# A change to a kernel

A Trainium2 kernel in raw Bass. Each change is traced through the code before it is run; then its result is given, and at the end why.

## The inputs

From the reference program:

~~~python
kernel_name = 'mk_gnn_resnorm_d1_gnn_r64_507f1e'
_drawn_inputs = setup_inputs
def setup_inputs(seed: int=0):
    np.random.seed(seed)
    _w = jnp.asarray
    def _rec_inputs():
        import jax
        import jax.numpy as jnp
        _gk = jax.random.key(seed)
        x = -0.0003713 + 1 * jax.random.normal(jax.random.fold_in(_gk, 1), (50000, 256), jnp.float32)
        src = jax.random.randint(jax.random.fold_in(_gk, 2), (12500,), 0, 50000, jnp.int32)
        dst = jnp.minimum((50000 * jax.random.uniform(jax.random.fold_in(_gk, 3), (12500,)) ** 2.0).astype(jnp.int32), 49999)
        _o = jnp.argsort(dst, stable=True)
        src = src[_o]
        dst = dst[_o]
        edge_type_8 = jax.random.randint(jax.random.fold_in(_gk, 12), (12500,), 0, 8, jnp.int32)
        return (x, src, dst, edge_type_8)
    x, src, dst, edge_type_8 = _rec_inputs()
    def _L0_gnn_setup():
        import jax, jax.numpy as jnp
        import numpy as np
        N_NODES = 50000
        N_EDGES = 12500
        IN_FEAT = 256
        OUT_FEAT = 256
        NUM_RELS = 8
        ALPHA = 0.5
        key = jax.random.key(seed)
        k1, k2, k3, k4, k5, k6 = jax.random.split(key, 6)
        x = jax.random.normal(k1, (N_NODES, IN_FEAT), dtype=jnp.float32)
        edge_index = jax.random.randint(k2, (2, N_EDGES), 0, N_NODES, dtype=jnp.int64)
        edge_type = jax.random.randint(k3, (N_EDGES,), 0, NUM_RELS, dtype=jnp.int64)
        gain = float(np.sqrt(2.0))
        lim_w = gain * float(np.sqrt(6.0 / (IN_FEAT + OUT_FEAT)))
        weight = jax.random.uniform(k4, (NUM_RELS, IN_FEAT, OUT_FEAT), dtype=jnp.float32, minval=-lim_w, maxval=lim_w)
        loop_weight = jax.random.uniform(k5, (IN_FEAT, OUT_FEAT), dtype=jnp.float32, minval=-lim_w, maxval=lim_w)
        h_bias = jnp.zeros((OUT_FEAT,), dtype=jnp.float32)
        return {'edge_index': edge_index, 'x': x, 'edge_type': edge_type, 'weight': weight, 'h_bias': h_bias, 'loop_weight': loop_weight}
    _L0_gnn_all = _L0_gnn_setup()
    _L0_gnn_in = {k: v for k, v in _L0_gnn_all.items() if k in ('weight', 'h_bias', 'loop_weight')}
    del _L0_gnn_all
    return {'x': x, 'src': src, 'dst': dst, 'edge_type_8': edge_type_8, 'L0_gnn_weight': _L0_gnn_in['weight'], 'L0_gnn_h_bias': _L0_gnn_in['h_bias'], 'L0_gnn_loop_weight': _L0_gnn_in['loop_weight']}
def setup_inputs(seed=0):
    import zlib
    import numpy as np
    out = dict(_drawn_inputs(seed))
    spreads = {'L0_gnn_h_bias': (0.0, 0.1)}
    factors = {}
    for name, (base, spread) in spreads.items():
        noise = np.random.default_rng([zlib.crc32(name.encode()), seed]).standard_normal(out[name].shape)
        drawn = base * np.exp(spread * noise) if base else spread * noise
        out[name] = jnp.asarray(drawn.astype(out[name].dtype))
    for name, factor in factors.items():
        out[name] = (out[name] * factor).astype(out[name].dtype)
    return out
~~~

## The kernel

This version passes the check below. Parts that the changes do not touch are left out, as marked.

~~~python
from contextlib import ExitStack
import numpy as np
import concourse.bass as bass
from concourse import mybir
ALU = mybir.AluOpType
ACT = mybir.ActivationFunctionType
F32 = mybir.dt.float32
F32R = mybir.dt.float32r
I32 = mybir.dt.int32
AX_X = mybir.AxisListType.X
P = 128
SKIP = 1 << 20
EPS = 1e-5
RUN = P - 1
XT_RING = 2
Y_RING = 4
BLOCK_RING = 4
LATE = 3
ROWS_RING = 4
FIX_RING = 8
FIRST = 8
DENSE = 4
class Phase:
    def __init__(self, kinds, n, before):
        self.kinds, self.n, self.size = kinds, n, len(kinds)
        self.before = dict(before)
    def after(self):
        return {k: v + self.n * self.kinds.count(k) for k, v in self.before.items()}
class Pair:
    def __init__(self, phases, at, s, j):
        self.phases, self.at, self.s, self.j = phases, at, s, j
        self.phase = phases[at]
        self.kind = self.phase.kinds[j]
        self.looped = not isinstance(s, int)
    def count(self, kinds):
        ph = self.phase
        fixed = sum(ph.before[k] + ph.kinds[:self.j].count(k) for k in kinds)
        per = sum(ph.kinds.count(k) for k in kinds)
        return self.s * per + fixed
    def fixed(self, kinds):
        ph = self.phase
        mine = sum(ph.before[k] + ph.kinds[:self.j].count(k) for k in kinds)
        return mine if self.looped else mine + self.s * sum(ph.kinds.count(k) for k in kinds)
    def turns(self, kinds, ring):
        ph = self.phase
        per = sum(ph.kinds.count(k) for k in kinds)
        if self.looped:
            assert per % ring == 0, (ph.kinds, kinds, ring)
            return self.s * (per // ring) + self.fixed(kinds) // ring
        return self.fixed(kinds) // ring
    def ahead(self, d):
        if self.looped:
            k = self.j + d
            step, j = k // self.phase.size, k % self.phase.size
            return Pair(self.phases, self.at, self.s + step if step else self.s, j)
        at, k = self.at, self.s * self.phase.size + self.j + d
        while k < 0:
            at -= 1
            if at < 0:
                return None
            k += self.phases[at].n * self.phases[at].size
        while k >= self.phases[at].n * self.phases[at].size:
            k -= self.phases[at].n * self.phases[at].size
            at += 1
            if at == len(self.phases):
                return None
        return Pair(self.phases, at, k // self.phases[at].size, k % self.phases[at].size)
def nth(p, kind, n):
    way = 1 if n > 0 else -1
    d = 0
    while n:
        d += way
        q = p.ahead(d)
        if q is None:
            return None
        if q.kind == kind:
            n -= way
    return q
def walk(eng, phases, step):
    for at, ph in enumerate(phases):
        peel = ph.n < 4
        def once(s):
            for j in range(ph.size):
                step(Pair(phases, at, s, j))
# ... lines 85 to 92 left out
def past(eng, sem):
    eng.sem_inc(sem, 1)
def wait(eng, sem, value):
    if isinstance(value, int) and value <= 0:
        return
    eng.wait_ge(sem, value)
def gnn_layernorm_kernel(nc, x, src, dst, rel, weight, bias, loop_weight, out):
    N, D = x.shape
    E = src.shape[0]
    R = weight.shape[0]
    KT = D // P
    C = float(np.float32(0.5) ** np.float32(0.5))
    EC = -(-E // P)
    EROWS, EREST = E // EC, E % EC
    MT = (E + R * (P - 1)) // P
    MPAIRS = -(-MT // 2)
    MTP = 2 * MPAIRS
    FT = -(-E // RUN)
    FPAIRS = -(-FT // 2)
    FTP = 2 * FPAIRS
    BROWS = 4 * P
    BLOCKS = N // BROWS
    LEFT = N - BLOCKS * BROWS
    assert 2 * P < LEFT < 3 * P and KT == 2 and FTP * RUN >= E
    REST = LEFT - 2 * P
    MAIN = 2 * BLOCKS + 2
    first, dense = FIRST, DENSE
    thin = MPAIRS // 8 - dense
    mix_rest = MPAIRS % 8
    fix_rest = FPAIRS % 8
    pause = MAIN - 8 * first - 8 * dense - 16 * thin - 2 * mix_rest - FPAIRS
    assert pause >= 4
    phases, before = [], {"m": 0, "g": 0, "f": 0}
    for kinds, n in (("m" * 8, first), ("gm" * 8, dense), ("gmm" * 8, thin), ("gmm" * mix_rest, 1), ("m" * pause, 1),
                     ("fm" * 8, FPAIRS // 8), ("m" * fix_rest + "f" * fix_rest, 1)):
        if kinds and n:
            phases.append(Phase(kinds, n, before))
            before = phases[-1].after()
    assert before == {"m": MAIN, "g": MPAIRS, "f": FPAIRS}
    FIX_FROM = MAIN - FPAIRS
    BEHIND = 4
    EARLY = FPAIRS - 3
    def written(fixed_main):
        return fixed_main // 2 - 3
    EARLY_ROW, EARLY_STEP = BROWS * written(FIX_FROM + BEHIND) - 3 * BROWS // 4, BROWS // 4
    assert all(EARLY_ROW + EARLY_STEP * i <= BROWS * written(FIX_FROM + i // 2 + BEHIND) for i in range(2 * EARLY))
    SORT_PER = 7
    assert EC % (2 * SORT_PER) == 0
    WINDOWS = 10
    CHUNKS = FTP // WINDOWS
    assert CHUNKS * WINDOWS == FTP and CHUNKS % 2 == 0 and WINDOWS <= 4 * BLOCK_RING
    UNIT = 8
    UNITS = -(-FTP // UNIT)
    KEYS = 1 + UNITS * UNIT * RUN + 1
    MROWS = FTP * RUN + 1
    grouped = nc.dram_tensor("grouped", (P * MTP, 2), I32).ap()
    message_rows = nc.dram_tensor("message_rows", (MROWS, D), F32).ap()
    padded_dst = nc.dram_tensor("padded_dst", (KEYS,), I32).ap()
    with ExitStack() as ctx:
        def sb(name, shape, dt):
            return ctx.enter_context(nc.sbuf_tensor(name, shape, dt))
        def sem(name):
            return ctx.enter_context(nc.semaphore(name))
# ... lines 156 to 158 left out
        w_main = sb("w_main", [P, KT * D], F32)
# ... lines 160 to 163 left out
        xt_high = sb("xt_high", [P, Y_RING, 2 * D], F32R)
        xt_low = sb("xt_low", [P, Y_RING, 2 * D], F32R)
        xt_full = sb("xt_full", [P, Y_RING, 2 * D], F32)
        gathered = sb("gathered", [P, 2 * ROWS_RING, D], F32)
        message_out = sb("message_out", [P, 4, D], F32)
        message_in = sb("message_in", [P, 8, D], F32)
        keys = sb("keys", [P, 2, UNIT * RUN], I32)
        same = sb("same", [P, 4, P], F32)
        ident = sb("ident", [P, P], F32)
        bias_b = sb("bias_b", [P, D], F32)
        list_at = sb("list_at", [P, MTP, 2], I32)
        src_at, edge_at = list_at[:, :, 0], list_at[:, :, 1]
        fix_at = sb("fix_at", [P, FTP], I32)
        src_stage = sb("src_stage", [P, 16], I32)
# ... lines 178 to 202 left out
        at = [0]
        def scratch(n, dt=F32):
            a = work[:, at[0]:at[0] + n]
            at[0] += n
            assert at[0] <= work.shape[1]
            return a if dt == F32 else a.bitcast(dt)
# ... lines 209 to 212 left out
        count, total, prior, tiles_f, incl, start, offset, tot_f = (scratch(R) for _ in range(8))
# ... lines 214 to 217 left out
        upper, ones = scratch(P), scratch(P)
# ... lines 219 to 225 left out
        xt_ps = [ctx.enter_context(nc.psum_tensor(f"xt_ps{i}", [P, 2 * D], F32)) for i in range(XT_RING)]
        y_ps = [ctx.enter_context(nc.psum_tensor(f"y_ps{i}", [P, 2 * D], F32)) for i in range(Y_RING)]
        misc_ps = ctx.enter_context(nc.psum_tensor("misc_ps", [P, 512], F32))
# ... lines 229 to 236 left out
        counts_ready = sem("counts_ready")
        counts_summed = sem("counts_summed")
# ... lines 239 to 252 left out
        low_done = sem("low_done")
# ... lines 254 to 300 left out
        def block_rows(table, b):
            return table[bass.ds(b * BROWS, BROWS), :].rearrange("(p t) d -> p t d", t=4)
        def ln_group(p):
            n = p.fixed("mf")
            return p.turns("mf", 2), (n // 2) % 4, n % 2
        def y_tile(p, t):
            if p.kind == "f":
                return y_fix[:, p.fixed("f") % FIX_RING, t, :]
            m = p.fixed("m")
            return y_out[:, (m // 2) % BLOCK_RING, 2 * (m % 2) + t, :]
        def has_carry(p, t):
            return t == 0 or nth(p, "f", 1) is not None
        def sort_step(p):
            return p.count("m") if p.at == 0 and not p.looped and p.s == 0 else None
        def product_tile(p, t):
            q = p.fixed("mgf")
            if p.kind == "f":
                return y_ps[(q + 2 * t) % Y_RING][:, 0:D]
            return y_ps[q % Y_RING][:, t * D:(t + 1) * D]
# ... lines 320 to 322 left out
        def needs_repair(eng):
            eng.wait_ge(flag_ready, 1)
            return eng.value_load(repair_flag[0:1, 0:1], min_val=0, max_val=1 << 20) > 0
# ... lines 326 to 333 left out
            def load_block(b, slot):
                if isinstance(b, int) and b == BLOCKS:
                    sp.dma_start(x_in[:, slot, 0:2, :], x[b * BROWS:b * BROWS + 2 * P, :].rearrange("(p t) d -> p t d", t=2)).then_inc(x_loaded[slot], 16)
                    sp.dma_start(x_in[0:REST, slot, 2, :], x[N - REST:N, :]).then_inc(x_rest_loaded, 16)
                elif not isinstance(b, int) or b < BLOCKS:
                    sp.dma_start(x_in[:, slot, :, :], block_rows(x, b)).then_inc(x_loaded[slot], 16)
# ... lines 340 to 363 left out
            def load_keys(u, slot):
                sp.dma_start(keys[:, slot, :], padded_dst[bass.ds(u * (UNIT * RUN) + 1, UNIT * RUN)].partition_broadcast(P)).then_inc(keys_loaded[slot], 16)
            for u in range(2):
                load_keys(u, u)
            def load_messages(i, slot):
                for t in range(2):
                    sp.dma_start(message_in[:, 2 * slot + t, :], message_rows[bass.ds((i + t) * RUN, P), :]).then_inc(message_loaded[slot], 16)
            def step(p):
                if p.kind == "f":
                    slot = p.fixed("f") % 4
                    following = p.count("f") + 4
                    if p.looped or following < FPAIRS:
                        sp.wait_ge(product, p.count("mgf") + 1)
                        load_messages(following * 2, slot)
                    if slot == 3:
                        unit = p.turns("f", 4)
                        uslot = (p.fixed("f") // 4) % 2
                        if p.looped or unit + 2 < UNITS:
                            sp.wait_ge(same_built, (unit + 1) * UNIT)
                            load_keys(unit + 2, uslot)
                after_p = p.ahead(5)
                if not p.looped and after_p is not None and after_p.kind == "f" and after_p.count("f") == 0:
                    for i in range(2):
                        sp.wait_ge(scattered[i], 32 * ((MPAIRS + 1 - i) // 2))
                    for f in range(min(4, FPAIRS)):
                        load_messages(2 * f, f)
                if p.kind != "m" or p.fixed("m") % 2 == 0:
                    return
                b, slot = p.turns("m", 2), (p.fixed("m") // 2) % BLOCK_RING
                if p.looped or b + 4 <= BLOCKS:
                    sp.wait_ge(turned, p.count("mgf") + 1)
                    load_block(b + 4, slot)
                if p.looped or b >= LATE:
                    store_block(b - LATE, (slot - LATE) % BLOCK_RING, nth(p, "m", -2 * LATE))
            def store_block(b, slot, ends):
                sp.wait_ge(normed, ends.count("mf") + 1)
                if isinstance(b, int) and b == BLOCKS:
                    sp.dma_start(out[b * BROWS:b * BROWS + 2 * P, :].rearrange("(p t) d -> p t d", t=2), y_out[:, slot, 0:2, :]).then_inc(stored[slot], 16)
                    sp.dma_start(out[N - REST:N, :], y_out[0:REST, slot, 2, :]).then_inc(rest_stored, 16)
                else:
                    sp.dma_start(block_rows(out, b), y_out[:, slot, :, :]).then_inc(stored[slot], 16)
# ... lines 405 to 425 left out
        def _(pool):
# ... lines 427 to 448 left out
            def gather(at_list, column, slot, t):
                nc.gpsimd.indirect_dma_start(gathered[:, 2 * slot + t, :], None, x,
                                             bass.IndirectOffsetOnAxis(ap=at_list[:, column:column + 1], axis=0),
                                             bounds_check=N - 1, oob_is_err=False).then_inc(rows_gathered[slot], 16)
# ... lines 453 to 482 left out
            def write_fixes(at_list, column, slot, t):
                nc.gpsimd.indirect_dma_start(out, bass.IndirectOffsetOnAxis(ap=at_list[:, column:column + 1], axis=0),
                                             y_fix[:, slot, t, :], None,
                                             bounds_check=N - 1, oob_is_err=False).then_inc(fix_scattered[slot], 16)
            def stage(p, kind, width, to, of, lead):
                base = p.count(kind) * 2 + lead
                if not p.looped:
                    skipped, width = max(0, -base), min(width, of.shape[1] - base)
                    if skipped >= width:
                        pool.sem_inc(staged, 1)
                        return
                    base, to = base + skipped, to[:, skipped:width]
                    width -= skipped
                nc.gpsimd.tensor_copy(to, of[:, bass.ds(base, width)]).then_inc(staged, 1)
            def wait_stored(blocks, turns=0):
                for i in range(BLOCK_RING):
                    pool.wait_ge(stored[i], 16 * (turns + (blocks + BLOCK_RING - 1 - i) // BLOCK_RING))
            def step(p):
                if p.kind == "m":
                    return
                if p.kind == "g":
                    slot, out_slot = p.fixed("g") % ROWS_RING, p.fixed("g") % 2
                    column = 2 * (p.fixed("g") % 8)
                    if column % 8 == 0:
                        stage(p, "g", 8, src_stage[:, column:column + 8], src_at, 2 * ROWS_RING)
                        stage(p, "g", 8, edge_stage[:, column:column + 8], edge_at, 0)
                        pool.wait_ge(staged, 2 * p.turns("g", 4) + 3)
                        past(pool, pool_past)
                    pool.wait_ge(turned, p.count("mgf") + 1)
                    if p.looped or p.count("g") + ROWS_RING < MPAIRS:
                        past(pool, pool_past)
                        for t in range(2):
                            gather(src_stage, column + t, slot, t)
                    else:
                        f = p.count("g") + ROWS_RING - MPAIRS
                        nc.gpsimd.memset(gathered[0:1, 2 * slot:2 * slot + 2, :], 0.0).then_inc(corner_zero, 1)
                        pool.wait_ge(corner_zero, f + 2)
                        pool.wait_ge(fix_lists_ready, 2)
                        for t in range(2):
                            gather(fix_at, 2 * f + t, slot, t)
                    pool.wait_ge(message_moved, p.count("g") + 1)
                    past(pool, pool_past)
                    for t in range(2):
                        nc.gpsimd.indirect_dma_start(message_rows, bass.IndirectOffsetOnAxis(ap=edge_stage[:, column + t:column + t + 1], axis=0),
                                                     message_out[:, 2 * out_slot + t, :], None,
                                                     bounds_check=MROWS - 1, oob_is_err=False).then_inc(scattered[out_slot], 16)
                    return
                slot = (MPAIRS + p.fixed("f")) % ROWS_RING
                column = 2 * (p.fixed("f") % 8)
                if column % 8 == 0:
                    if p.looped or p.count("f") > FIX_RING:
                        pool.wait_ge(moved, nth(p, "f", -1).count("mf") + 1)
                        past(pool, pool_past)
                    stage(p, "f", 8, fix_src_stage[:, column:column + 8], fix_at, 2 * ROWS_RING)
                    stage(p, "f", 8, fix_out_stage[:, column:column + 8], fix_at, -2 * BEHIND)
                    pool.wait_ge(staged, (MPAIRS + 3) // 4 * 2 + 2 * p.turns("f", 4) + 3)
                    past(pool, pool_past)
                if p.looped or p.count("f") + ROWS_RING < FPAIRS:
                    pool.wait_ge(turned, p.count("mgf") + 1)
                    past(pool, pool_past)
                    for t in range(2):
                        gather(fix_src_stage, column + t, slot, t)
                if p.looped or 0 <= p.count("f") - BEHIND < EARLY:
                    behind = nth(p, "f", -BEHIND)
                    pool.wait_ge(normed, behind.count("mf") + 1)
                    blocks = written(p.fixed("m"))
                    wait_stored(blocks, p.s * (p.phase.kinds.count("m") // 2 // BLOCK_RING) if p.looped else 0)
                    past(pool, pool_past)
                    for t in range(2):
                        write_fixes(fix_out_stage, column + t, behind.fixed("f") % FIX_RING, t)
            walk(pool, phases, step)
            end = Pair(phases, len(phases) - 1, 0, phases[-1].size - 1)
            for f in range(FPAIRS - BEHIND, FPAIRS):
                if f < EARLY:
                    wait_stored(written(MAIN))
                elif f == max(EARLY, FPAIRS - BEHIND):
                    wait_stored(BLOCKS + 1)
                    pool.wait_ge(rest_stored, 16)
                pool.wait_ge(normed, (end if f == FPAIRS - 1 else nth(end, "f", f + 1 - FPAIRS)).count("mf") + 1)
                for t in range(2):
                    write_fixes(fix_at, 2 * f + t, f % FIX_RING, t)
            for i in range(FIX_RING):
                pool.wait_ge(fix_scattered[i], 32 * ((FPAIRS + FIX_RING - 1 - i) // FIX_RING))
            with pool.If(needs_repair(pool)):
                pool.sem_inc(repair_open, 1)
                with pool.Fori(0, FTP) as i:
                    pool.wait_ge(rows_ready, i + 1)
                    past(pool, pool_past)
                    nc.gpsimd.indirect_dma_start(gathered[:, 0, :], None, x, bass.IndirectOffsetOnAxis(ap=rows_i[:, 0:1], axis=0),
                                                 bounds_check=N - 1, oob_is_err=False).then_inc(repair_gathered, 16)
                    pool.wait_ge(repair_result, i + 1)
                    past(pool, pool_past)
                    nc.gpsimd.indirect_dma_start(out, bass.IndirectOffsetOnAxis(ap=rows_i[:, 0:1], axis=0), repair_y, None,
                                                 bounds_check=N - 1, oob_is_err=False).then_inc(repair_written, 16)
                    pool.wait_ge(repair_written, 16 * i + 16)
                    pool.sem_inc(repair_done, 1)
        @block.vector
        def _(dve):
            steps = [0]
            def link(ins):
                steps[0] += 1
                ins.then_inc(dve_step, 1)
                dve.wait_ge(dve_step, steps[0])
# ... lines 586 to 601 left out
            link(nc.vector.tensor_tensor(oh, rel_f.unsqueeze(1).broadcast_to([P, R, EC]), riota.unsqueeze(2).broadcast_to([P, R, EC]), ALU.is_equal))
            nc.vector.tensor_reduce(count[:, :], oh, AX_X, ALU.add).then_inc(counts_ready, 1)
            link(nc.vector.tensor_tensor_scan(running[:, :], onehot[:, :], onehot[:, :], 0.0, ALU.add, ALU.max))
            link(nc.vector.tensor_copy(prior[:, 1:R], rn[:, 0:R - 1, EC - 1]))
            dve.wait_ge(loop_in, 16)
            link(nc.vector.tensor_scalar(w_main[:, :], loop_raw[:, :], C, None, ALU.mult))
            for k in range(KT):
                d = w_main[:, k * D + k * P:k * D + k * P + P]
                link(nc.vector.tensor_tensor(d, d, ident[:, :], ALU.add))
            link(nc.vector.tensor_copy(w_high[:, :], w_main[:, :]))
            nc.vector.tensor_tensor(w_low[:, :], w_main[:, :], w_high[:, :].bitcast(F32), ALU.subtract).then_inc(w_ready, 1)
            def prepare(k):
                if k == 1:
                    dve.wait_ge(counts_summed, 1)
                    link(nc.vector.tensor_copy(total[:, :], misc_ps[:, R:2 * R]))
                    link(nc.vector.tensor_scalar(tot_f[:, :], total[:, :], float(P - 1), None, ALU.add))
                    link(nc.vector.tensor_copy(tot_i[:, :], tot_f[:, :]))
                    link(nc.vector.tensor_scalar(tiles_i[:, :], tot_i[:, :], 7, None, ALU.logical_shift_right))
                    link(nc.vector.tensor_copy(tiles_f[:, :], tiles_i[:, :]))
                    link(nc.vector.tensor_tensor_scan(incl[:, :], tiles_f[:, :], tiles_f[:, :], 0.0, ALU.add, ALU.max))
                    link(nc.vector.tensor_tensor(start[:, :], incl[:, :], tiles_f[:, :], ALU.subtract))
                    link(nc.vector.scalar_tensor_tensor(out=offset[:, :], in0=start[:, :], scalar=float(P), in1=prior[:, :], op0=ALU.mult, op1=ALU.subtract))
                    link(nc.vector.scalar_tensor_tensor(out=count[:, :], in0=offset[:, :], scalar=-1.0, in1=misc_ps[:, 0:R], op0=ALU.add, op1=ALU.add))
                    link(nc.vector.tensor_tensor(pl, rn, count.unsqueeze(2).broadcast_to([P, R, EC]), ALU.add))
                    link(nc.vector.tensor_tensor(rn, pl, oh, ALU.mult))
                    link(nc.vector.tensor_reduce(pos_f[:, :], running.rearrange("p (r c) -> p c r", r=R), AX_X, ALU.add))
                if k == 2:
                    link(nc.vector.tensor_copy(pos_i[:, :], pos_f[:, :]))
                    link(nc.vector.tensor_scalar(hi_i[:, :], pos_i[:, :], 7, None, ALU.logical_shift_right))
                    link(nc.vector.tensor_scalar(lo_i[:, :], pos_i[:, :], P - 1, None, ALU.bitwise_and))
                    link(nc.vector.tensor_copy(hi_f[:, :], hi_i[:, :]))
                    link(nc.vector.tensor_copy(lo_f[:, :], lo_i[:, :]))
                    link(nc.vector.scalar_tensor_tensor(out=place_f[:, :], in0=lo_f[:, :], scalar=float(MTP), in1=hi_f[:, :], op0=ALU.mult, op1=ALU.add))
                    nc.vector.tensor_tensor(place_i[:, :], place_f[:, :], dead[:, :], ALU.add).then_inc(places_ready, 1)
                if k == 3:
                    ge = rel_ge[0:1, :].rearrange("p (k r) -> p k r", r=R - 1)
                    link(nc.vector.tensor_tensor(ge, iota_f[0:1, 0:MTP].unsqueeze(2).broadcast_to([1, MTP, R - 1]),
                                                 start[0:1, 1:R].unsqueeze(1).broadcast_to([1, MTP, R - 1]), ALU.is_ge))
                    link(nc.vector.tensor_reduce(rel_n[0:1, :], ge, AX_X, ALU.add))
                    link(nc.vector.tensor_scalar(w_offset[:, :], rel_n[0:1, :], float(KT * D), None, ALU.mult))
                if k == 4:
                    dve.wait_ge(keys_in, 32)
                    link(nc.vector.tensor_copy(key_f[0:FTP, :], key_i[0:FTP, :]))
                    link(nc.vector.tensor_copy(next_f[0:FTP, :], next_i[0:FTP, :]))
                    link(nc.vector.tensor_tensor(key_eq[0:FTP, :], key_f[0:FTP, :], next_f[0:FTP, :], ALU.is_equal))
                    link(nc.vector.scalar_tensor_tensor(out=key_at[0:FTP, :], in0=key_eq[0:FTP, :], scalar=float(SKIP), in1=key_f[0:FTP, :], op0=ALU.mult, op1=ALU.add))
                    nc.vector.memset(key_at[0:FTP, 0:1], float(SKIP)).then_inc(keys_ready, 1)
                if k == 5:
                    dve.wait_ge(keys_ready, 1)
                    dve.wait_ge(bound_made, 3)
                    link(nc.vector.tensor_tensor(key_eq[0:FTP, :], key_f[0:FTP, :], next_f[0:FTP, :], ALU.is_gt))
                    link(nc.vector.scalar_tensor_tensor(out=key_eq[0:FTP, :], in0=next_f[0:FTP, :], scalar=0.0, in1=key_eq[0:FTP, :],
                                                        op0=ALU.is_ge, op1=ALU.mult))
                    link(nc.vector.tensor_scalar(next_f[0:FTP, :], key_at[0:FTP, :], early_bound[0:FTP, 0:1], None, ALU.is_ge))
                    link(nc.vector.scalar_tensor_tensor(out=next_f[0:FTP, :], in0=key_at[0:FTP, :], scalar=float(N), in1=next_f[0:FTP, :],
                                                        op0=ALU.is_lt, op1=ALU.mult))
                    link(nc.vector.tensor_tensor(next_f[0:FTP, :], next_f[0:FTP, :], key_eq[0:FTP, :], ALU.add))
                    nc.vector.tensor_reduce(disorder[0:FTP, :], next_f[0:FTP, :], AX_X, ALU.add).then_inc(disorder_ready, 1)
                if k == 7:
                    dve.wait_ge(keys_turned, 1)
                    link(nc.vector.tensor_scalar(disorder[:, :], misc_ps[:, 384:385], 0.5, float(SKIP), ALU.is_gt, ALU.mult))
                    nc.vector.tensor_copy(repair_flag[:, :], disorder[0:1, :]).then_inc(flag_ready, 1)
                    nc.vector.tensor_copy(row_key[:, :], misc_ps[:, 128:128 + FTP]).then_inc(fix_lists_ready, 1)
                    nc.vector.tensor_scalar(fix_at[:, :], misc_ps[:, 256:256 + FTP], disorder[:, 0:1], None, ALU.add).then_inc(fix_lists_ready, 1)
                    dve.wait_ge(fix_lists_ready, 2)
            def low(p):
                if p is None or p.kind != "m":
                    return
                slot = p.fixed("mgf") % Y_RING
                dve.wait_ge(copied, p.count("mgf") + 1)
                nc.vector.tensor_tensor(xt_low[:, slot, :], xt_ps[slot % XT_RING][:, :], xt_high[:, slot, :].bitcast(F32), ALU.subtract).then_inc(low_done, 1)
            def same_keys(p):
                if p is None or p.kind != "f":
                    return
                slot, unit_slot = p.fixed("f") % 4, (p.fixed("f") // 4) % 2
                if slot == 0:
                    dve.wait_ge(keys_loaded[unit_slot], 16 * (p.turns("f", 8) + 1))
                user = nth(p, "f", -2)
                if user is not None:
                    dve.wait_ge(product, user.count("mgf") + 1)
                for t in range(2):
                    key = row_key[:, bass.ds(p.count("f") * 2 + t, 1)]
                    k0 = (2 * slot + t) * RUN
                    to = same[:, 2 * (slot % 2) + t, :]
                    nc.vector.tensor_scalar(to[:, 1:P], keys[:, unit_slot, k0:k0 + RUN], key, None, ALU.is_equal).then_inc(same_built, 0 + 1)
                    nc.vector.tensor_scalar(to[:, 0:1], keys[:, unit_slot, k0 + RUN - 1:k0 + RUN], key, None, ALU.is_equal).then_inc(same_built, 1)
            def reciprocals(p):
                if p is None or p.kind == "g":
                    return
                g, slot, half = ln_group(p)
                if half == 0:
                    return
                dve.wait_ge(std_ready, g + 1)
                wait(dve, normed, (g - 3) * 2)
                nc.vector.reciprocal(rstd[:, slot, :], std[:, slot, :]).then_inc(rstd_ready, 1)
            def shifts(p):
                if p is None or p.kind == "g":
                    return
                g, slot, half = ln_group(p)
                if half == 0:
                    return
                dve.wait_ge(rstd_ready, g + 1)
                nc.vector.scalar_tensor_tensor(out=shift[:, slot, :], in0=mean_var[:, slot, :, 0], scalar=-1.0, in1=rstd[:, slot, :],
                                               op0=ALU.mult, op1=ALU.mult).then_inc(scale_ready, 1)
            def aggregate(p):
                if p is None or p.kind == "g":
                    return
                g, slot, half = ln_group(p)
                dve.wait_ge(stats_done, p.count("mf") * 2 + 2)
                past(dve, dve_past)
                for t in range(2):
                    nc.vector.bn_aggr(mean_var[:, slot, 2 * half + t, :], stats[:, slot, 2 * half + t, :]).then_inc(moments, 1)
# ... lines 714 to 716 left out
            def step(p):
                low(p.ahead(2))
                prepare(sort_step(p))
                same_keys(p.ahead(3))
                if sort_step(p) == 0:
                    dve.wait_ge(weights_in, 32)
                if p.kind != "g":
                    g, slot, half = ln_group(p)
                    q = p.fixed("mgf") % Y_RING
                    dve.wait_ge(product, p.count("mgf") + 1)
                    if p.kind == "m" and p.fixed("m") % 2 == 0:
                        m = p.fixed("m") // 2
                        wait(dve, stored[m % BLOCK_RING], 16 * p.turns("m", 2 * BLOCK_RING))
                    if p.kind == "f":
                        wait(dve, fix_scattered[p.fixed("f") % FIX_RING], 32 * p.turns("f", FIX_RING))
                    bias_2 = bias_b[:, :].unsqueeze(1).broadcast_to([P, 2, D])
                    if p.kind == "m":
                        m = p.fixed("m")
                        to = y_out[:, (m // 2) % BLOCK_RING, 2 * (m % 2):2 * (m % 2) + 2, :]
                        nc.vector.tensor_tensor(to, y_ps[q][:, :].rearrange("p (t d) -> p t d", t=2), bias_2, ALU.add).then_inc(moved, 1)
                    else:
                        for t in range(2):
                            if has_carry(p, t):
                                dve.wait_ge(carried, p.count("f") * 2 + t + 1)
                            last = nc.vector.tensor_tensor(y_tile(p, t), product_tile(p, t), bias_b[:, :], ALU.add)
                        last.then_inc(moved, 1)
                reciprocals(p.ahead(-2))
                aggregate(p.ahead(-1))
                shifts(p.ahead(-2))
                if p.kind != "g":
                    n = p.count("mf")
                    dve.wait_ge(moved, n + 1)
                    past(dve, dve_past)
                    for t in range(2):
                        nc.vector.bn_stats(stats[:, slot, 2 * half + t, :], y_tile(p, t)).then_inc(stats_done, 1)
# ... lines 752 to 756 left out
            with dve.If(needs_repair(dve)):
# ... lines 758 to 764 left out
                with dve.Fori(0, FTP) as i:
                    def then(ins, k):
                        ins.then_inc(repair_chain, 1)
                        dve.wait_ge(repair_chain, i * 9 + k)
                        past(dve, dve_past)
# ... lines 770 to 781 left out
                    with dve.Fori(0, CHUNKS // 2) as c:
                        for half in range(2):
                            dve.wait_ge(chunk_used, i * CHUNKS + c * 2 + half + 1)
                            past(dve, dve_past)
                            for k in range(WINDOWS):
                                last = nc.vector.tensor_scalar(masks[half][:, k, :], own_keys[:, :], edge_key[:, bass.ds((c * 2 + half) * WINDOWS + k, 1)], None, ALU.is_equal)
                            last.then_inc(masks_built, 1)
                    dve.wait_ge(masks_built, i * CHUNKS + CHUNKS)
                    dve.sem_inc(own_keys_used, 1)
# ... lines 791 to 803 left out
        def _(act):
            def copy_xt(p):
                if p is None:
                    return
                n, slot = p.count("mgf"), p.fixed("mgf") % Y_RING
                act.wait_ge(turned, n + 1)
                wait(act, product, n - Y_RING + 1)
                to = xt_high if p.kind == "m" else xt_full
                nc.scalar.activation(to[:, slot, :], xt_ps[slot % XT_RING][:, :], ACT.Copy).then_inc(copied, 1)
            def carry(p, t):
                if p is None or p.kind != "f":
                    return
                if not has_carry(p, t):
                    return
                nxt = p if t == 0 else nth(p, "f", 1)
                slot = nxt.fixed("f") % 4
                act.wait_ge(message_loaded[slot], 32 * (nxt.turns("f", 4) + 1))
                if t == 0:
                    act.wait_ge(tile_sum, p.count("f") + 1)
                else:
                    act.wait_ge(product, p.count("mgf") + 1)
                nc.scalar.activation(message_in[0:1, 2 * slot + 1 - t, :], product_tile(p, t)[0:1, :], ACT.Copy).then_inc(carried, 1)
            def move_message(p):
                if p is None or p.kind != "g":
                    return
                q, slot = p.fixed("mgf") % Y_RING, p.fixed("g") % 2
                act.wait_ge(product, p.count("mgf") + 1)
                wait(act, scattered[slot], 32 * p.turns("g", 2))
                nc.scalar.activation(message_out[:, 2 * slot:2 * slot + 2, :], y_ps[q][:, :].rearrange("p (t d) -> p t d", t=2),
                                     ACT.Copy, scale=C).then_inc(message_moved, 1)
            def deviation(p):
                if p is None or p.kind == "g":
                    return
                g, slot, half = ln_group(p)
                if half == 0:
                    return
                act.wait_ge(moments, (g + 1) * 4)
                nc.scalar.activation(std[:, slot, :], mean_var[:, slot, :, 1], ACT.Sqrt, bias=eps[:, 0:1]).then_inc(std_ready, 1)
            def norm(p, t):
                if p.kind == "g":
                    return
                g, slot, half = ln_group(p)
                if t == 0:
                    act.wait_ge(scale_ready, g + 1)
                i = 2 * half + t
                a = nc.scalar.activation(y_tile(p, t), y_tile(p, t), ACT.Identity, scale=rstd[:, slot, i:i + 1], bias=shift[:, slot, i:i + 1])
                if t == 1:
                    a.then_inc(normed, 1)
# ... lines 852 to 857 left out
            def step(p):
                copy_xt(p.ahead(6))
                deviation(p.ahead(2))
                carry(p.ahead(4), 0)
                norm(p, 0)
                carry(p.ahead(4), 1)
                move_message(p.ahead(4))
                norm(p, 1)
            walk(act, phases, step)
            with act.If(needs_repair(act)):
                act.wait_ge(repair_open, 1)
                with act.Fori(0, FTP) as i:
                    act.wait_ge(repair_turned, i + 1)
                    past(act, act_past)
                    nc.scalar.activation(xt_full[:, 0, 0:D], xt_ps[0][:, 0:D], ACT.Copy).then_inc(repair_copied, 1)
                    act.wait_ge(repair_var, i + 1)
                    past(act, act_past)
# ... lines 875 to 879 left out
        def _(pe):
            def turn(p):
                if p is None:
                    return
                n, q = p.count("mgf"), p.fixed("mgf")
                if p.kind == "m":
                    m = p.fixed("m")
                    slot = (m // 2) % BLOCK_RING
                    if m % 2 == 0:
                        pe.wait_ge(x_loaded[slot], 16 * (p.turns("m", 2 * BLOCK_RING) + 1))
                    elif not p.looped and p.count("m") == MAIN - 1:
                        pe.wait_ge(x_rest_loaded, 16)
                    rows = [x_in[:, slot, 2 * (m % 2) + t, :] for t in range(2)]
                else:
                    gf = p.fixed("gf")
                    pe.wait_ge(rows_gathered[gf % ROWS_RING], 32 * (p.turns("gf", ROWS_RING) + 1))
                    rows = [gathered[:, 2 * (gf % ROWS_RING) + t, :] for t in range(2)]
                before = p.ahead(-1)
                if before is not None:
                    wait(pe, copied, n - 1)
                    wait(pe, low_done, before.count("m"))
                for t in range(2):
                    for k in range(KT):
                        last = nc.tensor.transpose(xt_ps[q % XT_RING][:, t * D + k * P:t * D + (k + 1) * P], rows[t][:, k * P:(k + 1) * P], ident[:, :])
                last.then_inc(turned, 1)
            def multiply(p, offsets):
                n, q = p.count("mgf"), p.fixed("mgf") % Y_RING
                pe.wait_ge(copied, n + 1)
                if p.kind == "m":
                    pe.wait_ge(low_done, p.count("m") + 1)
                for d in (Y_RING, 2):
                    user = p.ahead(-d)
                    if user is None or (d == 2 and "f" not in (p.kind, user.kind)):
                        continue
                    if user.kind == "g":
                        pe.wait_ge(message_moved, user.count("g") + 1)
                    else:
                        pe.wait_ge(moved, user.count("mf") + 1)
                for t in range(2):
                    to = product_tile(p, t)
                    def part(xt, w, k, start, stop):
                        return nc.tensor.matmul(to, xt[:, q, t * D + k * P:t * D + (k + 1) * P], w, start=start, stop=stop)
                    for k in range(KT):
                        ws = slice(k * D, (k + 1) * D)
                        end = k == KT - 1
                        if p.kind == "m":
                            part(xt_high, w_low[:, ws], k, k == 0, False)
                            part(xt_low, w_high[:, ws], k, False, False)
                            last = part(xt_high, w_high[:, ws], k, False, end)
                        elif p.kind == "g":
                            last = part(xt_full, w_rel[:, bass.ds(offsets[t] + k * D, D)], k, k == 0, end)
                        else:
                            part(xt_full, w_main[:, ws], k, k == 0, False)
                    if p.kind == "f":
                        f = p.count("f")
                        slot = p.fixed("f") % 4
                        if t == 0:
                            pe.wait_ge(message_loaded[slot], 32 * (p.turns("f", 4) + 1))
                            pe.wait_ge(same_built, f * 4 + 4)
                        wait(pe, carried, f * 2 + t)
                        last = nc.tensor.matmul(to, same[:, 2 * (slot % 2) + t, :], message_in[:, 2 * slot + t, :], start=False, stop=True)
                        if t == 0:
                            last.then_inc(tile_sum, 1)
                last.then_inc(product, 1)
            pe.wait_ge(pool_consts, 12)
            first_pair = Pair(phases, 0, 0, 0)
            turn(first_pair)
            turn(first_pair.ahead(1))
            pe.wait_ge(w_ready, 1)
            def step(p):
                offsets = None
                if p.kind == "g":
                    n = p.count("g") * 2
                    offsets = [pe.value_load(w_offset[0:1, bass.ds(n + t, 1)], min_val=0, max_val=(R - 1) * KT * D) for t in range(2)]
                turn(p.ahead(2))
                multiply(p, offsets)
                if sort_step(p) == 0:
                    pe.wait_ge(counts_ready, 1)
                    nc.tensor.matmul(misc_ps[:, 0:R], upper[:, :], count[:, :], start=True, stop=True)
                    nc.tensor.matmul(misc_ps[:, R:2 * R], ones[:, :], count[:, :], start=True, stop=True).then_inc(counts_summed, 1)
                if sort_step(p) == 6:
                    pe.wait_ge(keys_ready, 1)
                    nc.tensor.transpose(misc_ps[:, 128:128 + FTP], key_f[0:FTP, :], ident[0:FTP, 0:FTP])
                    nc.tensor.transpose(misc_ps[:, 256:256 + FTP], key_at[0:FTP, :], ident[0:FTP, 0:FTP])
                    pe.wait_ge(disorder_ready, 1)
                    nc.tensor.matmul(misc_ps[:, 384:385], ones[0:FTP, :], disorder[0:FTP, :], start=True, stop=True).then_inc(keys_turned, 1)
            walk(pe, phases, step)
            with pe.If(needs_repair(pe)):
                pe.wait_ge(repair_open, 1)
                pe.sem_inc(chunk_used, 2)
                with pe.Fori(0, FTP) as i:
                    pe.wait_ge(repair_gathered, 16 * i + 16)
                    past(pe, pe_past)
                    for k in range(KT):
                        last = nc.tensor.transpose(xt_ps[0][:, k * P:(k + 1) * P], gathered[:, 0, k * P:(k + 1) * P], ident[:, :])
                    last.then_inc(repair_turned, 1)
                    pe.wait_ge(repair_copied, i + 1)
                    past(pe, pe_past)
# ... lines 978 to 980 left out
                    with pe.Fori(0, CHUNKS // 2) as c:
                        for half in range(2):
# ... lines 983 to 985 left out
                            for k in range(WINDOWS):
                                last = nc.tensor.matmul(to, masks[half][:, k, :], message_chunk[half][:, k, :], start=False, stop=False)
                            last.then_inc(chunk_used, 1)
                    nc.tensor.matmul(to, zero[:, 0:P], zero[:, 0:D], start=False, stop=True).then_inc(repair_product, 1)
_INS = ["x", "src", "dst", "edge_type_8", "L0_gnn_weight", "L0_gnn_h_bias", "L0_gnn_loop_weight"]
def kernel(**inputs):
# ... lines 992 to 995 left out
    for name in _INS:
        a = np.ascontiguousarray(inputs[name])
        arrays[f"in_{name}"] = a
        args.append(nc.dram_tensor(f"in_{name}", a.shape, mybir.dt.from_np(a.dtype), kind="ExternalInput").ap())
    args.append(nc.dram_tensor("out_rows", inputs["x"].shape, F32, kind="ExternalOutput").ap())
# ... lines 1001 to 1004 left out
~~~

## The check

Each version is built for the chip and then run in the instruction-level simulator with its race detector on. The run must end, and the outputs must be finite and agree with the reference within bounds. A version can fail by a data race, a semaphore race, a deadlock, NaN or inf, wrong values, a read of memory that it has not written, or a refusal by the build. The simulator fills memory that was never written with NaN and refuses most reads of bytes that still belong to an earlier tile.

## Change 1, to the kernel above

~~~diff
--- before.py
+++ after.py
@@ -19,6 +19,8 @@
 ROWS_RING = 4
 FIX_RING = 8
 FIRST = 8
+PLAIN = (2, 5, 7)
+TAIL = 4
 DENSE = 4
 class Phase:
     def __init__(self, kinds, n, before):
@@ -32,6 +34,7 @@
         self.phase = phases[at]
         self.kind = self.phase.kinds[j]
         self.looped = not isinstance(s, int)
+        self.plain = self.kind != "m" or (at == 0 and j in PLAIN)
     def count(self, kinds):
         ph = self.phase
         fixed = sum(ph.before[k] + ph.kinds[:self.j].count(k) for k in kinds)
@@ -119,12 +122,13 @@
     first, dense = FIRST, DENSE
     thin = MPAIRS // 8 - dense
     mix_rest = MPAIRS % 8
-    fix_rest = FPAIRS % 8
+    mixed = (FPAIRS - TAIL) // 8
+    fix_rest = FPAIRS - 8 * mixed - TAIL
     pause = MAIN - 8 * first - 8 * dense - 16 * thin - 2 * mix_rest - FPAIRS
     assert pause >= 4
     phases, before = [], {"m": 0, "g": 0, "f": 0}
     for kinds, n in (("m" * 8, first), ("gm" * 8, dense), ("gmm" * 8, thin), ("gmm" * mix_rest, 1), ("m" * pause, 1),
-                     ("fm" * 8, FPAIRS // 8), ("m" * fix_rest + "f" * fix_rest, 1)):
+                     ("fm" * 8, mixed), ("fm" * fix_rest + "m" * TAIL + "f" * TAIL, 1)):
         if kinds and n:
             phases.append(Phase(kinds, n, before))
             before = phases[-1].after()
@@ -168,7 +172,7 @@
         message_out = sb("message_out", [P, 4, D], F32)
         message_in = sb("message_in", [P, 8, D], F32)
         keys = sb("keys", [P, 2, UNIT * RUN], I32)
-        same = sb("same", [P, 4, P], F32)
+        same = sb("same", [P, 8, P], F32)
         ident = sb("ident", [P, P], F32)
         bias_b = sb("bias_b", [P, D], F32)
         list_at = sb("list_at", [P, MTP, 2], I32)
@@ -667,6 +671,9 @@
             def low(p):
                 if p is None or p.kind != "m":
                     return
+                if p.plain:
+                    dve.sem_inc(low_done, 1)
+                    return
                 slot = p.fixed("mgf") % Y_RING
                 dve.wait_ge(copied, p.count("mgf") + 1)
                 nc.vector.tensor_tensor(xt_low[:, slot, :], xt_ps[slot % XT_RING][:, :], xt_high[:, slot, :].bitcast(F32), ALU.subtract).then_inc(low_done, 1)
@@ -676,13 +683,13 @@
                 slot, unit_slot = p.fixed("f") % 4, (p.fixed("f") // 4) % 2
                 if slot == 0:
                     dve.wait_ge(keys_loaded[unit_slot], 16 * (p.turns("f", 8) + 1))
-                user = nth(p, "f", -2)
+                user = nth(p, "f", -4)
                 if user is not None:
                     dve.wait_ge(product, user.count("mgf") + 1)
                 for t in range(2):
                     key = row_key[:, bass.ds(p.count("f") * 2 + t, 1)]
                     k0 = (2 * slot + t) * RUN
-                    to = same[:, 2 * (slot % 2) + t, :]
+                    to = same[:, 2 * slot + t, :]
                     nc.vector.tensor_scalar(to[:, 1:P], keys[:, unit_slot, k0:k0 + RUN], key, None, ALU.is_equal).then_inc(same_built, 0 + 1)
                     nc.vector.tensor_scalar(to[:, 0:1], keys[:, unit_slot, k0 + RUN - 1:k0 + RUN], key, None, ALU.is_equal).then_inc(same_built, 1)
             def reciprocals(p):
@@ -808,7 +815,7 @@
                 n, slot = p.count("mgf"), p.fixed("mgf") % Y_RING
                 act.wait_ge(turned, n + 1)
                 wait(act, product, n - Y_RING + 1)
-                to = xt_high if p.kind == "m" else xt_full
+                to = xt_full if p.plain else xt_high
                 nc.scalar.activation(to[:, slot, :], xt_ps[slot % XT_RING][:, :], ACT.Copy).then_inc(copied, 1)
             def carry(p, t):
                 if p is None or p.kind != "f":
@@ -905,7 +912,7 @@
             def multiply(p, offsets):
                 n, q = p.count("mgf"), p.fixed("mgf") % Y_RING
                 pe.wait_ge(copied, n + 1)
-                if p.kind == "m":
+                if not p.plain:
                     pe.wait_ge(low_done, p.count("m") + 1)
                 for d in (Y_RING, 2):
                     user = p.ahead(-d)
@@ -922,10 +929,12 @@
                     for k in range(KT):
                         ws = slice(k * D, (k + 1) * D)
                         end = k == KT - 1
-                        if p.kind == "m":
+                        if not p.plain:
                             part(xt_high, w_low[:, ws], k, k == 0, False)
                             part(xt_low, w_high[:, ws], k, False, False)
                             last = part(xt_high, w_high[:, ws], k, False, end)
+                        elif p.kind == "m":
+                            last = part(xt_full, w_main[:, ws], k, k == 0, end)
                         elif p.kind == "g":
                             last = part(xt_full, w_rel[:, bass.ds(offsets[t] + k * D, D)], k, k == 0, end)
                         else:
@@ -937,7 +946,7 @@
                             pe.wait_ge(message_loaded[slot], 32 * (p.turns("f", 4) + 1))
                             pe.wait_ge(same_built, f * 4 + 4)
                         wait(pe, carried, f * 2 + t)
-                        last = nc.tensor.matmul(to, same[:, 2 * (slot % 2) + t, :], message_in[:, 2 * slot + t, :], start=False, stop=True)
+                        last = nc.tensor.matmul(to, same[:, 2 * slot + t, :], message_in[:, 2 * slot + t, :], start=False, stop=True)
                         if t == 0:
                             last.then_inc(tile_sum, 1)
                 last.then_inc(product, 1)
~~~

### Trace

1. The hunks in order.
   - Constants: `PLAIN = (2, 5, 7)`, `TAIL = 4`.
   - `Pair.plain`: true for g and f, and for m pairs at j 2, 5, 7 of phase 0.
   - Phase list: `mixed`, a new `fix_rest`, and a last phase `"fm" * fix_rest + "m" * TAIL + "f" * TAIL`.
   - `same`: four tiles become eight, +2048 bytes per partition.
   - `low`: for a plain m, `dve.sem_inc(low_done, 1)` replaces the subtraction.
   - `same_keys`: waits on the f four back instead of two; the tile is `2 * slot + t`.
   - `copy_xt`: the destination is chosen by `plain`.
   - `multiply`: the wait on `low_done` and the three-matmul form apply to non-plain pairs only; a plain m uses `xt_full` with `w_main`.
   - The f matmul reads `same[:, 2 * slot + t, :]`.

2. Sizes. EC = 98, MT = 105, MPAIRS = 53, FPAIRS = 50, FTP = 100, BLOCKS = 97, MAIN = 196, thin = 2, mix_rest = 5, pause = 8. New: mixed = 46 // 8 = 5 and fix_rest = 50 - 40 - 4 = 6. f: 40 + 6 + 4 = 50. m in the last two phases: 40 + 10 = 50, as before. The assertion on `before` holds.

3. Does the early-write bound survive the new tail? For f up to 45 the m count is still 146 + f. For f 46 to 49 it is 196, so `written` gives 95, at least the asserted value for pairs 42 to 45. SP stores block `b - LATE`; at m = 195, b = 97 and block 94 is stored, which makes 95 blocks. That SP step precedes f46 in the walk. After the walk f = 46 waits for 95 blocks, equal to `written(146 + 46 + 4)`. No early write and no missing store.

4. Tail order: f45 m191 m192 m193 m194 m195 f46 f47 f48 f49. Banks: an f at q uses q and q + 2. f46 meets the m two back, and `for d in (Y_RING, 2)` waits `moved` of it because an f is involved. f48 reuses f46's two banks, again covered by d = 2. f47 uses the other two. `moved` of an f follows `dve.wait_ge(carried, ...)`, so ACT's read of the bank is over as well.

5. Can four adjacent f pairs deadlock? ACT at step s does `deviation(s+2)`, `carry(s+4, 0)`, `norm(s)`. The deviation and norm need DVE's step s+3. That step waits `product` of s+3, whose carries ACT issued at step s-1. It also starts `same_keys(s+6)`: four f back is s+2 at the latest, and its product needs only carries up to ACT step s-2. With the old distance of two the user would be s+4, whose carry comes after that deviation, so the ring of four is what makes this tail possible. Message loads for f46 to f49 are issued at f42 to f45, and `fix_scattered` for those slots needs f38 to f41, written at Pool steps f42 to f45. No cycle.

6. `same` indices: slot = f % 4, tiles 0 to 7, each written by DVE and read by PE under the same index. `same_built` counts four per pair and `f * 4 + 4` matches. Reuse waits the product of f - 4, the last reader. SP's reload of keys at slot 3 first waits `product` of that f whenever it reloads (the last is f = 43, unit 12). The growth is 2 KiB; the total cannot be formed because allocations are left out.

7. Plain operands. PE reads `w_main` (F32) and `xt_full` (F32), a pairing the f branch already issues, with output in `y_ps`. Who writes `w_main` first? DVE, through `link`, before the `w_low` operation that increments `w_ready`; PE waits `w_ready` before the walk. `xt_full` is written by `copy_xt`, which waits `product` n - 3, so its slot is free. `start` at k = 0 and `stop` at k = 1 with `last` set: one group per half-bank, issued in turn as before. The flag's bank-wide clear touches only bits of a finished group.

8. `low_done` now has two kinds of increment on DVE. A real `low` increments through `nc.vector.tensor_tensor(...).then_inc(low_done, 1)`, at completion. A plain one is `dve.sem_inc(low_done, 1)`, with no wait before it. The Trainium skill, on PSUM, says an increment carried by a sequencer instruction waits only for earlier instructions to be dispatched, not completed. Can it overtake an earlier subtraction?

9. Middle trip, phase 0, pair 5. `low(4)` runs at DVE step 2. Later in that step DVE issues the `moved` addition and then `dve.wait_ge(moved, n + 1)` with `past(dve, dve_past)`. ScalarE, VectorE and GpSimd queues are strict FIFO by the same page, and the addition sits behind the subtraction, so once `moved` arrives the subtraction of pair 4 has been taken and finished. The `sem_inc` for pair 5 comes at step 3, after that barrier. The steady state is ordered; pair 7 likewise, and pair 2 on later trips.

10. First trip. Step 0 begins with `low(p.ahead(2))`, which is pair 2, plain. Pairs 0 and 1 must have had their `low` before the walk, since the walk never calls them and PE needs low_done 1 and 2. The lines that do it are left out (714 to 716 or 752 to 756). The printed `low` leaves no wait after its subtraction; only the next instruction could. If `low(1)` is followed by step 0, the bare `sem_inc` is next with nothing between. No `moved` wait has happened yet.

11. Values. With `low(0)` complete and `low(1)` in flight, low_done goes 1, then 2 by the `sem_inc`, then 3 by `low(1)`. PE `multiply` of pair 1 waits `low_done >= 2`, and `turn` of pair 3 waits `before.count("m")` = 2. Both can be met by the increment of pair 2. PE would then read `xt_low` slot 1 while DVE is writing it, and overwrite `xt_ps[1]` while DVE is reading it. Before the change every increment was an engine completion in FIFO order, so value 2 meant pair 1.

12. Does another wait close this? Multiply of pair 1 also waits `copied` 2, which ACT raises before the subtraction begins. `turn` of pair 3 waits `copied` 2, the same. `moved` waits begin at d = 4. Nothing printed ties PE to the end of `low(1)` other than `low_done`. On timing PE may well arrive late, after its product of pair 0, but that is not an order.

13. The mixed increments of `staged` in the starting kernel differ: each wait there asks for the total of both increments, so neither can stand in for the other. Here the wait asks for an intermediate value.

14. Weighing. Tail, banks, early writes, `same` ring and plain operands hold. What remains is the start of phase 0, where `low_done >= 2` can be satisfied by either pair 1's completion or pair 2's sequencer increment. It would be met first as a semaphore race, with a data race on `xt_low` and `xt_ps[1]` behind it. The doubt lies in the unprinted start-up lines, which may hold a wait. The forecast is a semaphore race.

Verdict before the run: it fails with a semaphore race (chance of passing: 36 in 100).

### Result

The version failed with a semaphore race.

~~~text
SemaphoreRace: PE (I-8519) waits for semaphore $131 low_done >= 1, which can be met by DVE (I-2942) (incremented it to 1) and also by DVE (I-2945) (incremented it to 3): on hardware the wait may pass after either.
~~~

## Trying a fix

Steps 8 to 11 found this fault. In the message PE waits for `low_done` >= 1, so pair 0 is exposed as well as pair 1: I-2942 reaches 1, while I-2945, likely the first plain `sem_inc`, reaches 3. That increment must follow every earlier `low` increment, which a wait beside it supplies.

~~~diff
--- before.py
+++ after.py
@@ -673,4 +673,5 @@
                     return
                 if p.plain:
+                    wait(dve, low_done, p.count("m"))
                     dve.sem_inc(low_done, 1)
                     return
~~~

DVE now holds the plain increment until `low_done` equals the number of m pairs before it. For pair 2 that is 2, so both subtractions have ended and every lower PE wait has its counted increments behind it. The wait asks only for work already issued on DVE, so it adds no cycle, and no count changes. The risks are a fault in the new tail that this one hid, and the left-out start-up lines; both look small. Chance of passing: 84 in 100.

The patched version passed the check.

The run confirms that the fault is gone; the patched version was not run on a chip. The patch cures it: the bare increment now follows the completions counted before it. The "must" in the try is stricter than the rule: an increment ordered after PE's lower waits would be safe too. At start-up DVE gives up queuing past pair 1's subtraction while that is in flight. For pairs 5 and 7 the wait adds no order, by step 9. "likely the first plain `sem_inc`" rests on left-out start-up lines. No other printed place needs mending.

## Why change 1 failed

The deciding rule is on the Trainium skill's PSUM page: a sequencer increment waits for earlier instructions to be dispatched, not completed. Before the change these waits were protected because every m pair did a subtraction, and its increment was a completion on a FIFO engine.

By that page a chip could be harmed (not run): PE could read unfinished `xt_low`, or overwrite `xt_ps[0]` under DVE's read, a bank collision.

The trace in hindsight. Steps 8, 10 and 11 decided it: the bare increment with no completion wait before it at start-up.

Step 11 looked only at the case "With `low(0)` complete" and named a wait for 2. The message names the wait for 1: the bare increment can overtake pair 0's subtraction too, a case the trace left out.

Step 10 rested on left-out lines for `low(0)` and `low(1)`; the message settles its doubt, as a protecting wait would have ordered the two increments that it names. Step 13 also leans on unprinted first stagings. The data race in step 14 is this same fault, and the patched version passed without it.

To carry over. When a skipped engine operation is replaced by a bare sequencer increment to keep a count whole, check every trip, the first included, for earlier operations on that semaphore that may still be in flight; a wait on an intermediate count can then be met by the wrong one.
